# A change to a kernel

A Trainium2 kernel in raw Bass. Each change is traced through the code before it is run; then its result is given, and at the end why.

## The kernel

This version passes the check below. Parts that the changes do not touch are left out, as marked.

~~~python
from contextlib import ExitStack
import concourse.bass as bass
from concourse import mybir
fp32 = mybir.dt.float32
fp32r = mybir.dt.float32r
bf16 = mybir.dt.bfloat16
i32 = mybir.dt.int32
u32 = mybir.dt.uint32
u16 = mybir.dt.uint16
ALU = mybir.AluOpType
ACT = mybir.ActivationFunctionType
AX = mybir.AxisListType
EPS = 1e-5
MASKED = -3.0e38
def rep(ap, dim, n):
    shape = list(ap.shape)
    shape[dim] = n
    return ap.broadcast_to(shape)
def vit_tower(nc, x, ln1_g, ln1_b, w_proj, b_proj, ln2_g, ln2_b, cls_token, pos_emb,
              wq_t, bq, wk_t, bk, wv_t, bv, router_w, router_b, w1, b1, w2, b2, ln_g, ln_b, out):
    IMAGES, PATCHES, PD = x.shape
    ED = w_proj.shape[1]
    L = PATCHES + 1
    PER = 128 // L
    P = 112
    TILES = -(-IMAGES // PER)
    LIVE_LAST = (IMAGES - PER * (TILES - 1)) * L
    PC = PD // 128
    EC = ED // 128
    E, _, HID = w1.shape
    HC = HID // 128
    CAP = int(IMAGES * L * 1.5 / E)
    JT = -(-CAP // P)
    SLOTS = JT * P
    COLS = E * JT
    EARLY = 16
    Q = 2 * TILES
    HALF = PD // 2
    WAYS = 16
    SHIFTS = [28, 24, 20, 16, 12, 8, 4, 0]
    XB_N = 4
    SKIP = 4096
    assert IMAGES * L + PER * L < SKIP
    assert Q + 2 < 64 and P <= 128
    KEYS = TILES * P
    ctx = ExitStack()
    with ctx:
        def sb(name, shape, dt=fp32):
            return ctx.enter_context(nc.sbuf_tensor(name, shape, dt))
        def sem(name):
            return ctx.enter_context(nc.semaphore(name))
        XW = 2 * ED + 1
        GC = 2 * ED
        x2_rows = nc.dram_tensor("x2_rows", [(Q + 2) * 128, XW], fp32, kind="Internal").ap()
        sums = nc.dram_tensor("sums", [1 + E * SLOTS, ED], fp32, kind="Internal").ap()
# ... lines 56 to 90 left out
        w2r = stage[:, EC * HID:2 * EC * HID].rearrange("p (k o) -> p k o", k=HC)
        rows = sb("rows", [P, max(3 * JT * ED, Q * (P + COLS) // 2)])
        sm, prev, fin = (rows[:, k * JT * ED:(k + 1) * JT * ED].rearrange("p (j f) -> p j f", j=JT) for k in range(3))
        ohlo = rows[:, 0:Q * P // 2].bitcast(bf16).rearrange("p (q c k) -> p q c k", c=P, k=2)
        ohhi = rows[:, Q * P // 2:Q * (P + COLS) // 2].bitcast(bf16).rearrange("p (q c k) -> p q c k", c=COLS, k=2)
        scratch128 = sb("scratch", [128, 14 * ED])
        scratch = scratch128[0:P, :]
        zero = sb("zero", [P, XW])
        keys = scratch128[:, 0:KEYS]
        wqs = scratch128[:, 0:EC * ED].rearrange("p (c e) -> p c e", c=EC)
        wks = scratch128[:, EC * ED:2 * EC * ED].rearrange("p (c e) -> p c e", c=EC)
        bqrep = scratch128[:, 2 * EC * ED:2 * EC * ED + EC * P].rearrange("p (c r) -> p c r", c=EC)
        vrepa = scratch[:, 0:EARLY * 128].rearrange("p (t m) -> p t m", m=128)
        vrepb = scratch[:, KEYS:KEYS + (TILES - EARLY) * 128].rearrange("p (t m) -> p t m", m=128)
        xstat = sb("xstat", [P, 2, 6])
        xmv = sb("xmv", [P, 2])
        zstat = sb("zstat", [P, 6])
        zmv = sb("zmv", [P, 2])
        z2 = sb("z2", [P, ED])
# ... lines 110 to 130 left out
        H = held[:, 0:TILES * ED].rearrange("p (t f) -> p t f", t=TILES)
        xg = held[:, :].rearrange("p (s j f) -> p s j f", s=XB_N, j=JT)
        LG = sb("LG", [P, E, TILES])
# ... lines 134 to 139 left out
        dl = sb("dl", [P, TILES])
        ed = sb("ed", [P, TILES])
# ... lines 142 to 144 left out
        V = sb("V", [P, E, TILES])
        V2 = sb("V2", [P, E, TILES])
        pidx = sb("pidx", [128, 1], i32)
        NR = len(SHIFTS)
        wayi = sb("wayi", [128, 1], i32)
        magic = sb("magic", [128, 1])
        wsh = sb("wsh", [128, NR], i32)
        step2 = sb("step2", [128, NR + 1], i32)
        cand = sb("cand", [128, NR + 1], i32)
        rest = sb("rest", [128, NR], i32)
        thr = cand[:, NR:NR + 1]
        cnt = sb("cnt", [128, 1])
        won = sb("won", [128, 1], bf16)
# ... lines 158 to 174 left out
        iorow = sb("iorow", [P, P])
        locen = sb("locen", [P, P])
# ... lines 177 to 186 left out
        lotab = sb("lotab", [P, P, 2], bf16)
        hitab = sb("hitab", [P, COLS, 2], bf16)
        gidx = sb("gidx", [P, COLS], u32)
        didx = sb("didx", [P, COLS], u32)
        WS = EC * HID
        HB = 4 * WS
        XB = HB + 4 * SLOTS
# ... lines 194 to 200 left out
        junk = wproj.rearrange("p c e -> p (c e)")[:, 0:KEYS // 2].bitcast(bf16)
# ... lines 202 to 211 left out
        pz = ctx.enter_context(nc.psum_tensor("pz", [128, 2, 512], fp32))
        pall = ctx.enter_context(nc.psum_tensor("pall", [128, 6, 512], fp32))
        def bank(b):
            return pz[:, b, :] if b < 2 else pall[:, b - 2, :]
        def over_ways(a, b, of=None):
            of = V if of is None else of
            return rep(of[:, :, a:b].rearrange("p e (t a) -> p t e a", a=1), 3, WAYS)
        def by_pair(a, n):
            return rep(a.rearrange("p (q a k) -> p q a k", a=1, k=2), 2, n)
        def each_pair(tab, n):
            return rep(tab.rearrange("p (a c) k -> p a c k", a=1), 1, n)
        c_w = sem("c_w"); c_g = sem("c_g"); c_a = sem("c_a"); c_l = sem("c_l")
        c_pool = sem("c_pool"); c_dve = sem("c_dve"); c_idx = sem("c_idx"); c_pe = sem("c_pe")
# ... lines 225 to 236 left out
        t_sb = sem("t_sb"); v_sb = sem("v_sb"); s_ps = sem("s_ps"); s_msk = sem("s_msk"); s_nm0 = sem("s_nm0")
        s_nmx = sem("s_nmx")
        p_ok = sem("p_ok"); pT_ps = sem("pT_ps"); pT_sb = sem("pT_sb"); o_ps = sem("o_ps")
        r_inv = sem("r_inv"); g_h = sem("g_h"); g_st = sem("g_st"); g_mv = sem("g_mv")
        g_rs0 = sem("g_rs0"); g_rs = sem("g_rs"); g_nb = sem("g_nb"); x2_ok = sem("x2_ok")
        x2_out = [sem("x2_out0"), sem("x2_out1")]
        x2T_ps = sem("x2T_ps"); x2T_sb = sem("x2T_sb"); l_ps = sem("l_ps"); l_sb = sem("l_sb")
        d_seq = sem("d_seq")
        r_dl = sem("r_dl"); r_ed = sem("r_ed"); r_V = sem("r_V"); r_VT = sem("r_VT"); r_key = sem("r_key"); r_rep = sem("r_rep")
        r_won = sem("r_won"); r_tab = sem("r_tab")
        r_n = sem("r_n"); r_pick = sem("r_pick"); r_thr = sem("r_thr"); r_ge = sem("r_ge"); r_pos = sem("r_pos")
        r_lo = sem("r_lo"); r_val = sem("r_val"); r_list = sem("r_list"); r_idx = sem("r_idx")
        w1_in = [sem("w1_in0"), sem("w1_in1")]; w2_in = [sem("w2_in0"), sem("w2_in1")]
        w1_hi = sem("w1_hi"); w1_lo = sem("w1_lo"); w2_hi = sem("w2_hi"); w2_lo = sem("w2_lo")
        g_col = sem("g_col"); y_k = sem("y_k"); yt_sb = sem("yt_sb")
        g_in = [[sem(f"g_in{a}_{b}") for b in range(JT)] for a in range(XB_N)]
        p_in = [sem(f"p_in{b}") for b in range(JT)]
        gT_ps = sem("gT_ps"); x_hi = sem("x_hi"); x_lo = sem("x_lo"); h_hi = sem("h_hi")
        h_lo = sem("h_lo"); u_ps = sem("u_ps"); u_sb = sem("u_sb")
# ... lines 256 to 262 left out
        def live(t):
            return not isinstance(t, int) or 0 <= t < TILES
        def need(eng, s, n):
            if not isinstance(n, int) or n > 0:
                eng.wait_ge(s, n)
        ROOTS = [[(0, JT)]] * (E - 1) + [[(a, a + 2) for a in range(0, JT, 2)]]
        def roots(e, j):
            return e + 1 + (j // 2 if e == E - 1 else 0)
        turn = {}
        def plain(eng, *waits):
            for w, n in waits:
                need(eng, w, n)
            if not isinstance(waits[0][1], int):
                if eng.engine not in turn:
                    turn[eng.engine] = sem(f"turn_{len(turn)}")
                eng.sem_inc(turn[eng.engine], 1)
        N_W, N_G, N_A, N_L = 16 * 4, 16 * 4 * PER, 16 * 8, 16 * 4
        SKEW = 6
        STEPS = TILES + SKEW
        def pipeline(eng, step, lo_, hi_, first=0):
            assert (hi_ - lo_) % 4 == 0
            for i in range(first, lo_):
                step(i, i % 4)
            with eng.Fori(0, (hi_ - lo_) // 4) as j:
                for k in range(4):
                    step(j * 4 + lo_ + k, (lo_ + k) % 4)
            for i in range(hi_, STEPS):
                step(i, i % 4)
        def at(t):
            return t if isinstance(t, int) else bass.ds(t, 1)
        def tile_of(buf, t):
            if isinstance(t, int):
                return buf[:, t, :]
            return buf[:, bass.ds(t, 1), :].rearrange("p a f -> p (a f)")
        def col(buf, t):
            return buf[:, t:t + 1] if isinstance(t, int) else buf[:, bass.ds(t, 1)]
        @block.sync
        def _(sp):
            def load_x(t, slot):
                n = min(PER, IMAGES - PER * t) if isinstance(t, int) else PER
                for m in range(PER):
                    if m < n:
                        src = x[PER * t + m] if isinstance(t, int) else \
                            x[bass.ds(t * PER + m, 1)].rearrange("a r f -> (a r) f")
                        sp.dma_start(xin[m * L + 1:(m + 1) * L, slot, :], src).then_inc(x_in[slot], 16)
# ... lines 308 to 310 left out
            def store_gates(a, b):
                for k in range(2):
                    sp.dma_start(gate_v[:, k, a:b], gate[:, k, a:b], allow_slow_non_contiguous=True).then_inc(g_col, 16)
# ... lines 314 to 316 left out
            def load(done, dst_, src):
                sp.dma_start(dst_, src).then_inc(done, 16)
# ... lines 319 to 369 left out
            HALF_H, HALF_K = HID // 2, HC // 2
            def load_w1(e, h):
                cols = slice(h * HALF_H, (h + 1) * HALF_H)
                sp.dma_start(w1r[:, :, cols], w1[e].rearrange("(c p) h -> p c h", p=128)[:, :, cols])\
                    .then_inc(w1_in[h], 16)
            def load_w2(e, h):
                ks = slice(h * HALF_K, (h + 1) * HALF_K)
                sp.dma_start(w2r[:, ks, :], w2[e].rearrange("(k p) o -> p k o", p=128)[:, ks, :])\
                    .then_inc(w2_in[h], 16)
# ... lines 379 to 388 left out
            def store_sums(e):
                sp.wait_ge(y_sb, (e + 1) * JT)
                sp.dma_start(sums_v[:, e * JT:(e + 1) * JT, :], sm[:, :, :]).then_inc(s_out, 16)
# ... lines 392 to 409 left out
        def _(act):
            def load(done, dst_, src):
                nc.scalar.dma_start(dst_, src).then_inc(done, 16)
# ... lines 413 to 415 left out
            load(c_w, bproj[:, :], b_proj)
            act.wait_ge(c_pool, 1)
            nc.scalar.copy(ones2[:, :], onesrow[:, 0:P])
            def norm_x(t, slot):
                need(act, x_nb, t + 1)
                need(act, xT_ps, t)
                nc.scalar.activation(xn, xin[:, slot, :], ACT.Identity, bias=rs[:, 0, 2:3],
                                     scale=rs[:, 0, 1:2]).then_inc(x_n, 1)
            def high_x(t):
                need(act, xT_ps, t + 1)
                need(act, z_ps, t)
                nc.scalar.copy(xnTh.rearrange("p (b r) -> p b r", b=2), pz[:, :, 0:3 * P]).then_inc(xT_sb, 1)
            act.wait_ge(c_w, N_W)
            for c in range(PC):
# ... lines 430 to 434 left out
            def step(i, slot):
# ... lines 436 to 438 left out
                if live(t):
                    need(act, x2T_ps, t + 1)
                    need(act, l_ps, t)
                    nc.scalar.copy(x2T[:, :], bank(3)[:, 256:256 + EC * P]).then_inc(x2T_sb, 1)
                t = i + 1
                if live(t):
                    high_x(t)
                if isinstance(i, int) and i == 0:
                    act.wait_ge(c_wT, 2)
                    nc.scalar.copy(wqs[:, :, :], bank(3)[:, 0:EC * ED].rearrange("p (c e) -> p c e", c=EC)).then_inc(c_ws, 1)
                    nc.scalar.copy(wks[:, :, :], bank(4)[:, 0:EC * ED].rearrange("p (c e) -> p c e", c=EC)).then_inc(c_ws, 1)
                t = i - 3
                if live(t):
                    need(act, pT_ps, t + 1)
                    need(act, o_ps, t)
                    nc.scalar.copy(probT[:, :], bank(5)[0:P, 128:128 + P]).then_inc(pT_sb, 1)
                t = i - 2
                if live(t):
# ... lines 457 to 463 left out
                if live(t):
                    plain(act, (x1T_ps, t - 1), (h_nb, t + 1))
                    nc.scalar.activation(x1[:, odd, :], tile_of(H, t), ACT.Identity, bias=rs[:, 2, 2:3],
                                         scale=rs[:, 2, 1:2]).then_inc(x1_ok, 1)
                t = i - 5
                if live(t):
# ... lines 470 to 473 left out
                if live(t):
                    plain(act, (z_2, t + 1), (z_rs, t + 1))
                    nc.scalar.activation(tile_of(H, t), z2[:, :], ACT.Copy, scale=rs[:, 1, 1:2]).then_inc(z_sc, 1)
                if isinstance(i, int) and i == 1:
                    act.wait_ge(c_qk, 1)
                    nc.scalar.copy(wqk[:, :, :], bank(3)[:, 0:EC * ED].rearrange("p (c e) -> p c e", c=EC)).then_inc(c_tv, 1)
                    nc.scalar.copy(tb[:, :], bank(4)[:, 0:EC]).then_inc(c_tv, 1)
                    nc.scalar.copy(wv[:, :, ED], bank(4)[:, EC:2 * EC]).then_inc(c_tv, 1)
                    nc.scalar.copy(bvb[:, ED:ED + 1], bank(4)[0:P, 2 * EC:2 * EC + 1]).then_inc(c_tv, 1)
                t = i + 2
                if live(t):
                    norm_x(t, (slot + 2) % 4)
                t = i - 4
                if live(t):
                    plain(act, (x2T_ps, t - 1), (x2_out[par], 16 * (t // 2) if isinstance(t, int) else (t - par) * 8),
                          (g_nb, t + 1))
                    nc.scalar.activation(x2[:, par, :], tile_of(H, t), ACT.Identity, bias=rs[:, 3, 2:3],
                                         scale=rs[:, 3, 1:2]).then_inc(x2_ok, 1)
                t = i - 1
                if live(t):
                    need(act, x1T_ps, t + 1)
                    need(act, s_ps, t - 1)
                    nc.scalar.copy(x1T[:, odd, :], bank(6)[:, 0:EC * P]).then_inc(x1T_sb, 1)
                t = i - 2
                if live(t):
                    need(act, s_nmx, t + 1)
                    need(act, pT_ps, t)
                    need(act, g_h, t - 1)
                    nc.scalar.activation(prob[:, :], masked[:, :], ACT.Exp, bias=nmax[:, 0:1], scale=1.0 / ED,
                                         accum_out=psumr[:, par:par + 1]).then_inc(p_ok, 1)
                if isinstance(i, int) and i == TILES + 2:
                    act.wait_ge(r_dl, 1)
                    nc.scalar.activation(ed[:, 0:EARLY], dl[:, 0:EARLY], ACT.Exp).then_inc(r_ed, 1)
            pipeline(act, step, 6, 18)
            act.wait_ge(r_V, 1)
            nc.scalar.copy(vrepa.rearrange("p t (e w) -> p t e w", w=WAYS), over_ways(0, EARLY)).then_inc(r_rep, 1)
            act.wait_ge(r_dl, 2)
            nc.scalar.activation(ed[:, EARLY:TILES], dl[:, EARLY:TILES], ACT.Exp).then_inc(r_ed, 1)
            act.wait_ge(r_VT, 1)
            nc.scalar.copy(keys[:, 0:8 * P].rearrange("p (b r) -> p b r", b=2), pz[:, :, 0:4 * P]).then_inc(r_key, 1)
            nc.scalar.copy(keys[:, 8 * P:16 * P].rearrange("p (b r) -> p b r", b=2), pall[:, 0:2, 0:4 * P])\
                .then_inc(r_key, 1)
            act.wait_ge(r_VT, 2)
            nc.scalar.copy(keys[:, 16 * P:19 * P], pall[:, 2, 0:3 * P]).then_inc(r_key, 1)
            act.wait_ge(c_pool, 4)
            nc.scalar.copy(hitab[:, :, :], rep(iorow[:, 0:COLS].rearrange("p (c a) -> p c a", a=1), 2, 2)).then_inc(r_tab, 1)
            nc.scalar.copy(lotab[:, :, :], rep(locen[:, :].rearrange("p (c a) -> p c a", a=1), 2, 2)).then_inc(r_tab, 1)
            act.wait_ge(c_l, N_L)
            def w1_high(e, pr):
                act.wait_ge(w1_in[pr // 2], 16 * (e + 1))
                need(act, u_ps, (e - 1) * HC + 2 * pr + 2)
                cols = slice(pr * 256, (pr + 1) * 256)
                nc.scalar.copy(w1h[:, :, cols], w1r[:, :, cols]).then_inc(w1_hi, 1)
            def w2_high(e, pr):
                act.wait_ge(w2_in[pr // 2], 16 * (e + 1))
                need(act, y_k, (e - 1) * HC + 2 * pr + 2)
                ks = slice(2 * pr, 2 * pr + 2)
                nc.scalar.copy(w2h[:, ks, :], w2r[:, ks, :]).then_inc(w2_hi, 1)
            def x_high(e):
                act.wait_ge(gT_ps, e + 1)
                nc.scalar.copy(xgh[:, e % 2, :, :], pall[:, 4:6, 0:SLOTS]).then_inc(x_hi, 1)
            def gelu(e, k):
                u = e * HC + k
                act.wait_ge(u_ps, u + 1)
                need(act, h_lo, u - 1)
                nc.scalar.activation(hr[:, k % 2, :], bank(k % 2)[:, 0:SLOTS], ACT.Gelu,
                                     bias=col(b1t, u)).then_inc(u_sb, 1)
            def y_transposed(e):
                act.wait_ge(y_k, (e + 1) * HC)
                need(act, y_ps, 2 * e)
                for o in range(EC):
                    nc.scalar.activation(yT[:, o, :], pall[:, 2 * (e % 2) + o, 0:SLOTS], ACT.Identity,
                                         bias=col(b2t, e * EC + o)).then_inc(yt_sb, 1)
            def h_high(e, k):
                act.wait_ge(u_sb, e * HC + k + 1)
                nc.scalar.copy(hh[:, k % 2, :], hr[:, k % 2, :]).then_inc(h_hi, 1)
            for pr in range(2):
                w1_high(0, pr)
                w2_high(0, pr)
            nc.scalar.activation(warm[:, :], ed[:, 0:1], ACT.Gelu)
            x_high(0)
            for e in range(E):
                for k in range(HC):
                    gelu(e, k)
                    h_high(e, k)
                    if k == 0 and e > 0:
                        y_transposed(e - 1)
                    if k == 5 and e + 1 < E:
# ... lines 562 to 568 left out
        def _(pe):
            pe.wait_ge(c_pool, 1)
            pe.wait_ge(c_w, N_W)
            pe.wait_ge(c_dve, 1)
# ... lines 573 to 576 left out
            def turn_x(t):
                need(pe, x_n, t + 1)
                need(pe, xT_lo, t)
                for c in range(PC):
                    m = nc.tensor.transpose(bank(c // 3)[:, (c % 3) * P:(c % 3 + 1) * P],
                                            xn[:, c * 128:(c + 1) * 128], ident[0:P, 0:P])
                m.then_inc(xT_ps, 1)
# ... lines 584 to 693 left out
            pipeline(pe, step, 9, 21)
            pe.wait_ge(r_rep, 1)
            for t in range(EARLY):
                m = nc.tensor.transpose(bank(t // 4)[:, t % 4 * P:(t % 4 + 1) * P], vrepa[:, t, :], ident[0:P, 0:P])
            m.then_inc(r_VT, 1)
            for t in range(TILES - EARLY):
                if t % 3 == 0:
                    pe.wait_ge(r_rep, 2 + t // 3)
                m = nc.tensor.transpose(bank(4 + t // 3)[:, t % 3 * P:(t % 3 + 1) * P], vrepb[:, t, :], ident[0:P, 0:P])
                if t % 3 == 2:
                    m.then_inc(r_VT, 1)
            pe.wait_ge(r_key, 4)
            pe.wait_ge(c_pool, 4)
            for r in range(NR):
                pe.wait_ge(r_won, r + 1)
                nc.tensor.matmul(bank(r % 2)[:, 0:1], grp[:, :], won[:, :], start=True, stop=True).then_inc(r_n, 1)
            pe.wait_ge(r_pick, 1)
            nc.tensor.matmul(bank(2)[0:P, 0:E], onesf[:, 0:P], thrrow[:, :], start=True, stop=True).then_inc(r_thr, 1)
            pe.wait_ge(r_ge, 1)
            gev = ge[:, :, :, :].rearrange("p e s t -> p (e s t)")
            n = 2 * E * TILES
# ... lines 715 to 728 left out
            def gathered(e):
                need(pe, y_sb, (e - 1) * JT)
                need(pe, x_lo, e)
                for j in range(JT):
                    pe.wait_ge(g_in[e % XB_N][j], 16 * (e // XB_N + 1))
                    for c in range(EC):
                        m = nc.tensor.transpose(pall[:, 4 + c, j * P:(j + 1) * P],
                                                xg[:, e % XB_N, j, c * 128:(c + 1) * 128], ident[0:P, 0:P])
                m.then_inc(gT_ps, 1)
# ... lines 738 to 751 left out
            def project(e, k):
                if k == 0:
                    need(pe, yt_sb, EC * (e - 1))
                if k % 2 == 0:
                    pe.wait_ge(w2_lo, 4 * e + k // 2 + 1)
                pe.wait_ge(h_lo, e * HC + k + 1)
                for o in range(EC):
                    for n, (w, hs) in enumerate(((w2h, hh), (w2h, hl), (w2l, hh))):
                        m = nc.tensor.matmul(pall[:, 2 * (e % 2) + o, 0:SLOTS], w[:, k, o * 128:(o + 1) * 128],
                                             hs[:, k % 2, :], start=(k == 0 and n == 0),
                                             stop=(k == HC - 1 and n == 2))
                m.then_inc(y_k, 1)
            def by_slot(e):
                pe.wait_ge(yt_sb, EC * (e + 1))
                if e + 1 < E:
                    pe.wait_ge(x_lo, e + 2)
                for j in range(JT):
                    for o in range(EC):
                        at_ = (j % 2) * ED + o * 128
                        m = nc.tensor.transpose(pall[0:P, 4 + j // 2, at_:at_ + 128],
                                                yT[:, o, j * P:(j + 1) * P], ident[:, :])
                    if j % 2:
                        m.then_inc(y_ps, 1)
# ... lines 775 to 790 left out
        def _(dve):
            V_ = nc.vector
# ... lines 793 to 801 left out
            def link(inst):
                nonlocal seq
                seq += 1
                inst.then_inc(d_seq, 1)
                dve.wait_ge(d_seq, seq)
            def search_tables():
                V_.memset(magic[:, :], 2.0 ** 23)
                dve.wait_ge(c_idx, 1)
                link(V_.tensor_scalar(wayi[:, :], pidx[:, :], WAYS - 1, None, ALU.bitwise_and))
                link(V_.tensor_scalar(wsh[:, 0:1], wayi[:, :], 4, None, ALU.min))
                for r in range(1, NR):
                    V_.tensor_scalar(wsh[:, r:r + 1], wayi[:, :], SHIFTS[r], None, ALU.logical_shift_left)
                link(V_.tensor_scalar(cand[:, 0:1], wsh[:, 0:1], SHIFTS[0], None, ALU.logical_shift_left))
                for r in range(NR):
                    m = V_.scalar_tensor_tensor(step2[:, r + 1:r + 2], magic[:, :].bitcast(i32), SHIFTS[r],
                                                wsh[:, r:r + 1] if r else cand[:, 0:1],
                                                ALU.logical_shift_left, ALU.bitwise_xor)
                link(m)
                link(V_.tensor_tensor(step2[:, 1:NR], step2[:, 1:NR], wsh[:, 1:NR], ALU.bitwise_xor))
            search_tables()
            dve.wait_ge(c_w, N_W)
            dve.wait_ge(c_pool, 1)
            V_.tensor_copy(ln1bb[:, :, :], rep(ln1b[:, :].rearrange("p (c a) -> p c a", a=1), 2, 2)).then_inc(c_dve, 1)
            def stats_x(t, slot):
                need(dve, x_mv, t)
                if isinstance(t, int):
                    n = sum(min(PER, IMAGES - PER * s) for s in range(slot, t + 1, 4))
                    dve.wait_ge(x_in[slot], 16 * n)
                else:
                    dve.wait_ge(x_in[slot], (t - slot + 4) * (48 // 4))
                for hlf in range(2):
                    m = V_.bn_stats(xstat[:, hlf, :], xin[:, slot, hlf * HALF:(hlf + 1) * HALF])
                m.then_inc(x_st, 1)
            def aggr_x(t):
                plain(dve, (x_st, t + 1), (x_nb, t))
                V_.bn_aggr(xmv[:, :], xstat[:, :, :].rearrange("p a b -> p (a b)")).then_inc(x_mv, 1)
            def low_x(t):
                need(dve, xT_sb, t + 1)
                V_.tensor_tensor(xnTl.rearrange("p (b r) -> p b r", b=2), pz[:, :, 0:3 * P],
                                 xnTh.bitcast(fp32).rearrange("p (b r) -> p b r", b=2),
                                 ALU.subtract).then_inc(xT_lo, 1)
# ... lines 843 to 853 left out
            V_.tensor_tensor(zb[:, :], zb[:, :], zbh[:, :].bitcast(fp32), ALU.subtract).then_inc(c_zb, 1)
            V_.tensor_scalar(zbm[:, :], zbh[:, :].bitcast(fp32), ident[0:2, 0:1], None, ALU.mult).then_inc(c_zb, 1)
            dve.wait_ge(c_zb, 4)
            V_.scalar_tensor_tensor(zbias[:, :], zb[:, :], ident[0:2, 1:2], zbm[:, :], ALU.mult, ALU.add)\
# ... lines 858 to 862 left out
            def over_e(a):
                return a.rearrange("p e t -> p t e")
            def per_tile(a):
                return rep(a.rearrange("p (a t) -> p a t", a=1), 1, E)
            def best(a, b, k):
# ... lines 868 to 879 left out
                else:
                    V_.tensor_tensor(dl[:, a:b], m12[:, 1, a:b], m12[:, 0, a:b], ALU.subtract).then_inc(r_dl, 1)
            def gates(a, b, n):
                dve.wait_ge(r_ed, n)
                link(V_.tensor_scalar(dl[:, a:b], ed[:, a:b], 1.0, None, ALU.add))
                link(V_.reciprocal(gate[:, 0, a:b], dl[:, a:b]))
# ... lines 886 to 889 left out
                if a:
                    for h in range(2):
                        c, d = a + 3 * h, a + 3 * h + 3
                        V_.tensor_tensor(vrepb[:, 3 * h:3 * h + 3, :].rearrange("p t (e w) -> p t e w", w=WAYS),
                                         over_ways(c, d), over_ways(c, d, V2), ALU.add).then_inc(r_rep, 1)
                    dve.wait_ge(r_rep, 3)
                V_.tensor_tensor(V[:, :, a:b], V[:, :, a:b], V2[:, :, a:b], ALU.add).then_inc(r_V, 1)
            def step(i, slot):
                par = slot % 2
# ... lines 899 to 932 left out
                if live(t):
                    if isinstance(t, int) and t == 0:
                        dve.wait_ge(c_tv, 4)
                        dve.wait_ge(c_pool, 2)
                    need(dve, v_ps, t + 1)
                    need(dve, o_ps, t - 1)
# ... lines 939 to 975 left out
                if isinstance(i, int) and i == 5:
                    dve.wait_ge(c_pool, 4)
                    V_.tensor_copy(code[:, :].bitcast(u16), codef[:, :])
                if isinstance(i, int) and i in (TILES, TILES + 1):
                    dve.wait_ge(l_sb, EARLY)
                    best(0, EARLY, i - TILES)
                if isinstance(i, int) and i == TILES + 3:
                    gates(0, EARLY, 1)
            pipeline(dve, step, 6, 18)
            dve.wait_ge(l_sb, TILES)
            for k in range(2):
                best(EARLY, TILES, k)
            gates(EARLY, TILES, 2)
            BIG = 1.5 * 2.0 ** 23
            V_.tensor_scalar(hibase[:, :], f12[:, :, :].rearrange("p k t -> p (k t)"), -float(JT), BIG + JT * E,
                             ALU.mult, ALU.add)
            dve.wait_ge(r_VT, 3)
            V_.tensor_copy(keys[:, 19 * P:22 * P], pall[:, 3, 0:3 * P]).then_inc(r_key, 1)
            dve.wait_ge(r_key, 4)
            for r, sh in enumerate(SHIFTS):
                link(V_.tensor_scalar(junk, keys, cand[:, r:r + 1].bitcast(fp32), None, ALU.is_ge, ALU.add,
                                      accum_out=cnt[:, 0:1]))
                V_.tensor_scalar(won[:, :], cnt[:, 0:1], CAP - 0.5, None, ALU.is_ge).then_inc(r_won, 1)
                link(V_.tensor_tensor(rest[:, r:r + 1], cand[:, r:r + 1], step2[:, r + 1:r + 2], ALU.bitwise_xor))
                dve.wait_ge(r_n, r + 1)
                link(V_.scalar_tensor_tensor(cand[:, r + 1:r + 2], bank(r % 2)[:, 0:1].bitcast(i32), sh,
                                             rest[:, r:r + 1], ALU.logical_shift_left, ALU.bitwise_xor))
            V_.tensor_scalar(thrrow[:, :], pick[:, :], thr.bitcast(fp32), None, ALU.mult).then_inc(r_pick, 1)
            dve.wait_ge(r_thr, 1)
            thre = rep(bank(2)[0:P, 0:E].rearrange("p (e a) -> p e a", a=1), 2, TILES)
            V_.tensor_tensor(ge[:, :, 0, :], V[:, :, :], thre, ALU.is_gt)
            V_.tensor_tensor(ge[:, :, 1, :], V[:, :, :], thre, ALU.is_equal).then_inc(r_ge, 1)
            dve.wait_ge(r_pos, 1)
            n = 2 * E * TILES
            link(V_.tensor_tensor_scan(tincl[:, :], keep0[:, :, :].rearrange("p e t -> p (e t)"),
                                       bank(4)[0:P, 0:n], 0.0, ALU.mult, ALU.add))
# ... lines 1012 to 1023 left out
            link(V_.tensor_tensor(hib[:, :], hib[:, :], hibase[:, :], ALU.subtract))
            dve.wait_ge(r_tab, 2)
            link(V_.tensor_tensor(ohhi, by_pair(hi[:, :], COLS), each_pair(hitab[:, :, :], Q // 2), ALU.is_equal))
            V_.tensor_tensor(ohval[:, :, :, :], ohhi, by_pair(code[:, :], COLS), ALU.mult).then_inc(r_val, 1)
            link(V_.scalar_tensor_tensor(lo[:, :], hib[:, :], -float(P), s12f, ALU.mult, ALU.add))
            for h in range(2):
                qs = slice(h * Q // 4, (h + 1) * Q // 4)
                V_.tensor_tensor(ohlo[:, qs, :, :], by_pair(lo[:, h * Q // 2:(h + 1) * Q // 2], P),
                                 each_pair(lotab[:, :, :], Q // 4), ALU.is_equal).then_inc(r_lo, 1)
            V_.scalar_tensor_tensor(prow[:, :, :], f12[:, :, :], -float(SLOTS), s12[:, :, :], ALU.mult, ALU.add)
            V_.tensor_scalar(held2[:, :, :], s12[:, :, :], 0.0, None, ALU.not_equal)
# ... lines 1035 to 1043 left out
            V_.tensor_tensor(ohval2[:, :, :, :], ohhi, by_pair(code2[:, :, :].rearrange("p k t -> p (k t)"), COLS),
                             ALU.mult).then_inc(r_part, 1)
            def w1_low(e, pr):
                dve.wait_ge(w1_hi, 4 * e + pr + 1)
                cols = slice(pr * 256, (pr + 1) * 256)
                V_.tensor_tensor(w1l[:, :, cols], w1r[:, :, cols], w1h[:, :, cols].bitcast(fp32), ALU.subtract)\
                    .then_inc(w1_lo, 1)
            def w2_low(e, pr):
                dve.wait_ge(w2_hi, 4 * e + pr + 1)
                ks = slice(2 * pr, 2 * pr + 2)
                V_.tensor_tensor(w2l[:, ks, :], w2r[:, ks, :], w2h[:, ks, :].bitcast(fp32), ALU.subtract)\
                    .then_inc(w2_lo, 1)
# ... lines 1056 to 1072 left out
            def h_low(e, k):
                dve.wait_ge(h_hi, e * HC + k + 1)
                V_.tensor_tensor(hl[:, k % 2, :], hr[:, k % 2, :], hh[:, k % 2, :].bitcast(fp32), ALU.subtract)\
                    .then_inc(h_lo, 1)
            def x_low(e):
                dve.wait_ge(x_hi, e + 1)
                V_.tensor_tensor(xgl[:, e % 2, :, :], pall[:, 4:6, 0:SLOTS], xgh[:, e % 2, :, :].bitcast(fp32),
                                 ALU.subtract).then_inc(x_lo, 1)
            def row_sum(e, j):
# ... lines 1082 to 1088 left out
                if e == 0:
                    V_.tensor_scalar(sm[:, j, :], ps, gate_col, None, ALU.mult).then_inc(y_sb, 1)
                else:
                    dve.wait_ge(p_in[j], 16 * e)
                    V_.scalar_tensor_tensor(sm[:, j, :], ps, gate_col, prev[:, j, :], ALU.mult, ALU.add).then_inc(y_sb, 1)
            def row_stats(e, j):
                n = e * JT + j
                dve.wait_ge(y_sb, n + 1)
                need(dve, f_mv, n - j)
                V_.bn_stats(fstat[:, j, :], sm[:, j, :]).then_inc(f_st, 1)
            def row_mean(e, j):
                dve.wait_ge(f_st, e * JT + j + 1)
                need(dve, f_ok, e * JT)
                V_.bn_aggr(fmv[:, j, :], fstat[:, j, :]).then_inc(f_mv, 1)
            def row_diff(e, j):
                dve.wait_ge(f_mv, e * JT + j + 1)
                if j == 0:
                    need(dve, o_out, 16 * JT * e)
                V_.scalar_tensor_tensor(fin[:, j, :], sm[:, j, :], fmv[:, j, 0:1], lng[:, :],
                                        ALU.subtract, ALU.mult).then_inc(f_d, 1)
            def row_final(e, j):
                dve.wait_ge(f_d, e * JT + j + 1)
                dve.wait_ge(f_rs, roots(e, j))
                V_.scalar_tensor_tensor(fin[:, j, :], fin[:, j, :], frs[:, 1, j:j + 1], xg[:, e % XB_N, j, ED:GC],
                                        ALU.mult, ALU.add).then_inc(f_ok, 1)
# ... lines 1114 to 1157 left out
        def _(pool):
            G = nc.gpsimd
            p_seq = sem("p_seq")
            seq = 0
            def link(inst):
                nonlocal seq
                seq += 1
                inst.then_inc(p_seq, 1)
                pool.wait_ge(p_seq, seq)
# ... lines 1167 to 1170 left out
            G.affine_select(out=ident[:, :], in_=ident[:, :], compare_op=ALU.not_equal, fill=1.0, base=0,
                            pattern=[[-1, 128]], channel_multiplier=1).then_inc(c_pool, 1)
            link(G.memset(amask[:, :], MASKED))
            for m in range(PER):
# ... lines 1175 to 1181 left out
            G.affine_select(out=amask[:, :], in_=amask[:, :], compare_op=ALU.not_equal, fill=MASKED, base=0,
                            pattern=[[-1, P]], channel_multiplier=1).then_inc(c_pool, 1)
            pool.wait_ge(c_pool, 2)
            def rstd(slot, mv, ready, n, mid, done):
                plain(pool, (ready, n))
                G.tensor_scalar(rs[:, slot, 0:1], mv[:, 1:2], EPS, None, ALU.add).then_inc(mid, 1)
                need(pool, mid, n)
                G.tensor_tensor(rs[:, slot, 1:2], rs[:, slot, 0:1], neghalf[:, :], ALU.pow).then_inc(done, 1)
            def scaled(slot, mv, ready, n, mid, done, nb):
                rstd(slot, mv, ready, n, mid, done)
                plain(pool, (done, n))
                G.tensor_scalar(rs[:, slot, 2:3], mv[:, 0:1], rs[:, slot, 1:2], -1.0, ALU.mult, ALU.mult).then_inc(nb, 1)
            def scale_x(t):
                need(pool, x_n, t)
                scaled(0, xmv, x_mv, t + 1, x_rs0, x_rs, x_nb)
            for t in range(3):
                scale_x(t)
            def masks_table():
# ... lines 1200 to 1211 left out
                G.affine_select(out=pick[:, :], in_=onesf[:, 0:E], compare_op=ALU.is_equal, fill=0.0, base=0,
                                pattern=[[-WAYS, E]], channel_multiplier=1).then_inc(c_pool, 1)
            def live_table():
                link(G.memset(valid[:, :], 1.0))
                G.affine_select(out=valid[:, TILES - 1:TILES], in_=valid[:, TILES - 1:TILES], compare_op=ALU.is_gt,
                                fill=0.0, base=LIVE_LAST, pattern=[[0, 1]], channel_multiplier=-1)
                G.affine_select(out=valid[:, 0:TILES - 1], in_=valid[:, 0:TILES - 1], compare_op=ALU.is_gt,
                                fill=0.0, base=PER * L, pattern=[[0, TILES - 1]], channel_multiplier=-1)
                link(G.memset(keep0[:, :, :], 1.0))
                G.memset(keep0[:, :, 0:1], 0.0)
            def index_table():
                f = dict(allow_small_or_imprecise_dtypes=True)
                G.iota(erev[:, :, :], [[-1, E], [0, TILES]], base=E, channel_multiplier=0, **f)
                G.iota(iorow[:, :], [[1, P]], base=0, channel_multiplier=0, **f)
                link(G.iota(locen[:, :], [[1, P]], base=0, channel_multiplier=0, **f))
                G.tensor_scalar(locen[:, :], locen[:, :], 1.0, -(P - 1) / 2.0, ALU.mult, ALU.add)
                G.iota(codef[:, :], [[128, 2], [256, TILES]], base=66 * 128, channel_multiplier=1, **f).then_inc(c_pool, 1)
            def step(i, slot):
                t = i - 1
# ... lines 1231 to 1250 left out
                if live(t):
                    scale_x(t)
                t = i - 5
                if live(t):
                    if isinstance(t, int) and t == 0:
                        pool.wait_ge(c_l, N_L)
                    need(pool, x2_ok, t + 1)
                    G.tensor_tensor(tile_of(H, t), tile_of(H, t), lnb[:, :], ALU.add).then_inc(hb, 1)
            pipeline(pool, step, 7, 19)
            pool.wait_ge(r_idx, 1)
            for par in range(2):
                pool.wait_ge(x2_out[par], 16 * (TILES // 2))
            pool.wait_ge(s_fill, 48)
            pool.wait_ge(g_col, 64)
            pool.wait_ge(h_out, 16 * TILES)
            pool.wait_ge(o_pre, 16 * TILES)
            def gather(e):
                for j in range(JT):
                    k = e * JT + j
                    pool.indirect_dma_start(
                        xg[:, e % XB_N, j, :], None, x2_rows,
                        bass.IndirectOffsetOnAxis(ap=gidx[:, k:k + 1], axis=0)).then_inc(g_in[e % XB_N][j], 16)
            def gather_sums(e):
                pool.wait_ge(s_out, 16 * e)
                for j in range(JT):
                    k = e * JT + j
                    pool.indirect_dma_start(
                        prev[:, j, :], None, sums[0:1 + e * SLOTS, :],
                        bass.IndirectOffsetOnAxis(ap=sidx[:, k:k + 1], axis=0)).then_inc(p_in[j], 16)
            def root(e, g):
                a, b = ROOTS[e][g]
                pool.wait_ge(f_mv, e * JT + b)
                G.tensor_scalar(frs[:, 0, a:b], fmv[:, a:b, 1], EPS, None, ALU.add).then_inc(f_rs0, 1)
                pool.wait_ge(f_rs0, e + 1 + g)
                G.tensor_tensor(frs[:, 1, a:b], frs[:, 0, a:b], rep(neghalf[:, :], 1, b - a), ALU.pow).then_inc(f_rs, 1)
            def scatter(e):
                need(pool, o_out, 16 * JT * e)
                for j in range(JT):
                    k = e * JT + j
                    n = min(P, CAP - j * P)
                    pool.wait_ge(f_ok, k + 1)
                    pool.indirect_dma_start(
                        out, bass.IndirectOffsetOnAxis(ap=didx[0:n, k:k + 1], axis=0), fin[0:n, j, :], None,
                        bounds_check=IMAGES * L - 1, oob_is_err=False).then_inc(o_out, 16)
# ... lines 1295 to 1309 left out
def kernel(**inputs):
# ... lines 1311 to 1314 left out
    B, C, S, _ = a["x"].shape
    ED = a["L0_tok_W_proj"].shape[1]
    n = round((a["L0_tok_pos_emb"].shape[1] - 1) ** 0.5)
    p = S // n
    E, D, HID = a["L0_ffn_w1"].shape
# ... lines 1320 to 1336 left out
    ins = [nc.dram_tensor(k, v_.shape, mybir.dt.from_np(v_.dtype), kind="ExternalInput").ap()
           for k, v_ in arrays.items()]
    out = nc.dram_tensor("out", (B * (n * n + 1), ED), fp32, kind="ExternalOutput").ap()
# ... lines 1340 to 1343 left out
~~~

## The check

Each version is built for the chip and then run in the instruction-level simulator with its race detector on. The run must end, and the outputs must be finite and agree with the reference within bounds. A version can fail by a data race, a semaphore race, a deadlock, NaN or inf, wrong values, a read of memory that it has not written, or a refusal by the build. The simulator fills memory that was never written with NaN and refuses most reads of bytes that still belong to an earlier tile.

## Change 1, to the kernel above

~~~diff
--- before.py
+++ after.py
@@ -97,6 +97,16 @@
         scratch = scratch128[0:P, :]
         zero = sb("zero", [P, XW])
         keys = scratch128[:, 0:KEYS]
+        A_TILES = 2 * CAP // (PER * L)
+        A_COLS = A_TILES * P
+        assert A_TILES * PER * L == 2 * CAP and A_COLS % 2 == 0
+        keysa = sb("keysa", [128, A_COLS])
+        keysa_live = keysa[:, :].rearrange("p (t r) -> p t r", t=A_TILES)[:, :, 0:PER * L]
+        junka = sb("junka", [128, A_TILES * PER * L], bf16)
+        junka_v = junka[:, :].rearrange("p (t r) -> p t r", t=A_TILES)
+        canda = sb("canda", [128, 1])
+        canda0 = sb("canda0", [128, 1])
+        signs = sb("signs", [128, 1])
         wqs = scratch128[:, 0:EC * ED].rearrange("p (c e) -> p c e", c=EC)
         wks = scratch128[:, EC * ED:2 * EC * ED].rearrange("p (c e) -> p c e", c=EC)
         bqrep = scratch128[:, 2 * EC * ED:2 * EC * ED + EC * P].rearrange("p (c r) -> p c r", c=EC)
@@ -243,7 +253,8 @@
         x2T_ps = sem("x2T_ps"); x2T_sb = sem("x2T_sb"); l_ps = sem("l_ps"); l_sb = sem("l_sb")
         d_seq = sem("d_seq")
         r_dl = sem("r_dl"); r_ed = sem("r_ed"); r_V = sem("r_V"); r_VT = sem("r_VT"); r_key = sem("r_key"); r_rep = sem("r_rep")
-        r_won = sem("r_won"); r_tab = sem("r_tab")
+        r_won = sem("r_won"); r_ka = sem("r_ka"); r_odd = sem("r_odd"); r_cand = sem("r_cand"); r_ca = sem("r_ca")
+        r_sgn = sem("r_sgn"); r_all = sem("r_all"); r_tab = sem("r_tab")
         r_n = sem("r_n"); r_pick = sem("r_pick"); r_thr = sem("r_thr"); r_ge = sem("r_ge"); r_pos = sem("r_pos")
         r_lo = sem("r_lo"); r_val = sem("r_val"); r_list = sem("r_list"); r_idx = sem("r_idx")
         w1_in = [sem("w1_in0"), sem("w1_in1")]; w2_in = [sem("w2_in0"), sem("w2_in1")]
@@ -505,20 +516,6 @@
                     act.wait_ge(r_dl, 1)
                     nc.scalar.activation(ed[:, 0:EARLY], dl[:, 0:EARLY], ACT.Exp).then_inc(r_ed, 1)
             pipeline(act, step, 6, 18)
-            act.wait_ge(r_V, 1)
-            nc.scalar.copy(vrepa.rearrange("p t (e w) -> p t e w", w=WAYS), over_ways(0, EARLY)).then_inc(r_rep, 1)
-            act.wait_ge(r_dl, 2)
-            nc.scalar.activation(ed[:, EARLY:TILES], dl[:, EARLY:TILES], ACT.Exp).then_inc(r_ed, 1)
-            act.wait_ge(r_VT, 1)
-            nc.scalar.copy(keys[:, 0:8 * P].rearrange("p (b r) -> p b r", b=2), pz[:, :, 0:4 * P]).then_inc(r_key, 1)
-            nc.scalar.copy(keys[:, 8 * P:16 * P].rearrange("p (b r) -> p b r", b=2), pall[:, 0:2, 0:4 * P])\
-                .then_inc(r_key, 1)
-            act.wait_ge(r_VT, 2)
-            nc.scalar.copy(keys[:, 16 * P:19 * P], pall[:, 2, 0:3 * P]).then_inc(r_key, 1)
-            act.wait_ge(c_pool, 4)
-            nc.scalar.copy(hitab[:, :, :], rep(iorow[:, 0:COLS].rearrange("p (c a) -> p c a", a=1), 2, 2)).then_inc(r_tab, 1)
-            nc.scalar.copy(lotab[:, :, :], rep(locen[:, :].rearrange("p (c a) -> p c a", a=1), 2, 2)).then_inc(r_tab, 1)
-            act.wait_ge(c_l, N_L)
             def w1_high(e, pr):
                 act.wait_ge(w1_in[pr // 2], 16 * (e + 1))
                 need(act, u_ps, (e - 1) * HC + 2 * pr + 2)
@@ -529,6 +526,36 @@
                 need(act, y_k, (e - 1) * HC + 2 * pr + 2)
                 ks = slice(2 * pr, 2 * pr + 2)
                 nc.scalar.copy(w2h[:, ks, :], w2r[:, ks, :]).then_inc(w2_hi, 1)
+            act.wait_ge(r_V, 1)
+            nc.scalar.copy(vrepa.rearrange("p t (e w) -> p t e w", w=WAYS), over_ways(0, EARLY)).then_inc(r_rep, 1)
+            act.wait_ge(r_dl, 2)
+            nc.scalar.activation(ed[:, EARLY:TILES], dl[:, EARLY:TILES], ACT.Exp).then_inc(r_ed, 1)
+            nc.scalar.activation(signs[:, :], canda0[:, :], ACT.Sign)
+            act.wait_ge(r_VT, 1)
+            nc.scalar.activation(keysa[:, :].rearrange("p (b r) -> p b r", b=2), pz[:, :, 0:A_COLS // 2], ACT.Copy,
+                                 scale=2.0 ** 64).then_inc(r_ka, 1)
+            nc.scalar.copy(keys[:, 8 * P:16 * P].rearrange("p (b r) -> p b r", b=2), pall[:, 0:2, 0:4 * P])\
+                .then_inc(r_key, 1)
+            act.wait_ge(r_VT, 2)
+            nc.scalar.copy(keys[:, 16 * P:19 * P], pall[:, 2, 0:3 * P]).then_inc(r_key, 1)
+            nc.scalar.copy(keys[:, 0:8 * P].rearrange("p (b r) -> p b r", b=2), pz[:, :, 0:4 * P]).then_inc(r_all, 1)
+            def signs_of(r):
+                act.wait_ge(r_cand, r + 1)
+                need(act, r_sgn, r)
+                nc.scalar.activation(canda[:, :], cand[:, r:r + 1].bitcast(fp32), ACT.Copy, scale=2.0 ** 64).then_inc(r_ca, 1)
+                act.wait_ge(r_ca, r + 1)
+                need(act, r_won, r)
+                nc.scalar.activation(junka_v, keysa_live, ACT.Sign, bias=canda[:, 0:1], scale=-1.0,
+                                     accum_out=signs[:, 0:1]).then_inc(r_sgn, 1)
+            act.wait_ge(r_odd, 1)
+            for r in range(NR - 1):
+                signs_of(r)
+                if r >= 3:
+                    (w2_high if r % 2 == 0 else w1_high)(0, (r - 3) // 2)
+            act.wait_ge(c_pool, 4)
+            nc.scalar.copy(hitab[:, :, :], rep(iorow[:, 0:COLS].rearrange("p (c a) -> p c a", a=1), 2, 2)).then_inc(r_tab, 1)
+            nc.scalar.copy(lotab[:, :, :], rep(locen[:, :].rearrange("p (c a) -> p c a", a=1), 2, 2)).then_inc(r_tab, 1)
+            act.wait_ge(c_l, N_L)
             def x_high(e):
                 act.wait_ge(gT_ps, e + 1)
                 nc.scalar.copy(xgh[:, e % 2, :, :], pall[:, 4:6, 0:SLOTS]).then_inc(x_hi, 1)
@@ -547,9 +574,6 @@
             def h_high(e, k):
                 act.wait_ge(u_sb, e * HC + k + 1)
                 nc.scalar.copy(hh[:, k % 2, :], hr[:, k % 2, :]).then_inc(h_hi, 1)
-            for pr in range(2):
-                w1_high(0, pr)
-                w2_high(0, pr)
             nc.scalar.activation(warm[:, :], ed[:, 0:1], ACT.Gelu)
             x_high(0)
             for e in range(E):
@@ -702,7 +726,8 @@
                 m = nc.tensor.transpose(bank(4 + t // 3)[:, t % 3 * P:(t % 3 + 1) * P], vrepb[:, t, :], ident[0:P, 0:P])
                 if t % 3 == 2:
                     m.then_inc(r_VT, 1)
-            pe.wait_ge(r_key, 4)
+            pe.wait_ge(r_key, 3)
+            pe.wait_ge(r_all, 1)
             pe.wait_ge(c_pool, 4)
             for r in range(NR):
                 pe.wait_ge(r_won, r + 1)
@@ -811,7 +836,9 @@
                 link(V_.tensor_scalar(wsh[:, 0:1], wayi[:, :], 4, None, ALU.min))
                 for r in range(1, NR):
                     V_.tensor_scalar(wsh[:, r:r + 1], wayi[:, :], SHIFTS[r], None, ALU.logical_shift_left)
-                link(V_.tensor_scalar(cand[:, 0:1], wsh[:, 0:1], SHIFTS[0], None, ALU.logical_shift_left))
+                V_.memset(canda0[:, :], 0.0)
+                V_.tensor_scalar(cand[:, 0:1], wsh[:, 0:1], SHIFTS[0], None, ALU.logical_shift_left).then_inc(r_cand, 1)
+                dve.wait_ge(r_cand, 1)
                 for r in range(NR):
                     m = V_.scalar_tensor_tensor(step2[:, r + 1:r + 2], magic[:, :].bitcast(i32), SHIFTS[r],
                                                 wsh[:, r:r + 1] if r else cand[:, 0:1],
@@ -991,15 +1018,23 @@
                              ALU.mult, ALU.add)
             dve.wait_ge(r_VT, 3)
             V_.tensor_copy(keys[:, 19 * P:22 * P], pall[:, 3, 0:3 * P]).then_inc(r_key, 1)
-            dve.wait_ge(r_key, 4)
+            dve.wait_ge(r_key, 3)
             for r, sh in enumerate(SHIFTS):
-                link(V_.tensor_scalar(junk, keys, cand[:, r:r + 1].bitcast(fp32), None, ALU.is_ge, ALU.add,
-                                      accum_out=cnt[:, 0:1]))
-                V_.tensor_scalar(won[:, :], cnt[:, 0:1], CAP - 0.5, None, ALU.is_ge).then_inc(r_won, 1)
+                if r < NR - 1:
+                    link(V_.tensor_scalar(junk[:, A_COLS:KEYS], keys[:, A_COLS:KEYS], cand[:, r:r + 1].bitcast(fp32), None,
+                                          ALU.is_ge, ALU.add, accum_out=cnt[:, 0:1]))
+                    dve.wait_ge(r_sgn, r + 1)
+                    V_.tensor_scalar(won[:, :], cnt[:, 0:1], 2.0, signs[:, 0:1], ALU.mult, ALU.is_ge).then_inc(r_won, 1)
+                else:
+                    dve.wait_ge(r_all, 1)
+                    link(V_.tensor_scalar(junk, keys, cand[:, r:r + 1].bitcast(fp32), None, ALU.is_ge, ALU.add,
+                                          accum_out=cnt[:, 0:1]))
+                    V_.tensor_scalar(won[:, :], cnt[:, 0:1], CAP - 0.5, None, ALU.is_ge).then_inc(r_won, 1)
                 link(V_.tensor_tensor(rest[:, r:r + 1], cand[:, r:r + 1], step2[:, r + 1:r + 2], ALU.bitwise_xor))
                 dve.wait_ge(r_n, r + 1)
-                link(V_.scalar_tensor_tensor(cand[:, r + 1:r + 2], bank(r % 2)[:, 0:1].bitcast(i32), sh,
-                                             rest[:, r:r + 1], ALU.logical_shift_left, ALU.bitwise_xor))
+                V_.scalar_tensor_tensor(cand[:, r + 1:r + 2], bank(r % 2)[:, 0:1].bitcast(i32), sh,
+                                        rest[:, r:r + 1], ALU.logical_shift_left, ALU.bitwise_xor).then_inc(r_cand, 1)
+                dve.wait_ge(r_cand, r + 2)
             V_.tensor_scalar(thrrow[:, :], pick[:, :], thr.bitcast(fp32), None, ALU.mult).then_inc(r_pick, 1)
             dve.wait_ge(r_thr, 1)
             thre = rep(bank(2)[0:P, 0:E].rearrange("p (e a) -> p e a", a=1), 2, TILES)
@@ -1257,6 +1292,9 @@
                     need(pool, x2_ok, t + 1)
                     G.tensor_tensor(tile_of(H, t), tile_of(H, t), lnb[:, :], ALU.add).then_inc(hb, 1)
             pipeline(pool, step, 7, 19)
+            pool.wait_ge(r_ka, 1)
+            ki = keysa[:, :].bitcast(i32)
+            G.tensor_scalar(ki, ki, 1, None, ALU.bitwise_or).then_inc(r_odd, 1)
             pool.wait_ge(r_idx, 1)
             for par in range(2):
                 pool.wait_ge(x2_out[par], 16 * (TILES // 2))
~~~

### Trace

1. Hunks in order.
 - Allocations: `keysa`, `junka`, `canda`, `canda0`, `signs`.
 - Semaphores: `r_ka`, `r_odd`, `r_cand`, `r_ca`, `r_sgn`, `r_all`.
 - ACT: the tail block moves below `w1_high`/`w2_high`. It gains a scaled copy from `pz`, a Sign warm-up, seven `signs_of` rounds and the four first-expert weight copies, with `hitab`/`lotab` after them. The old copy loop goes.
 - PE: `r_key` 4 becomes `r_key` 3 plus `r_all` 1.
 - DVE: `canda0` memset, `r_cand` in place of `link` on `cand`, rounds 0 to 6 count only columns from `A_COLS`, round 7 counts all.
 - Pool: `bitwise_or` with 1 on `keysa` after the pipeline.

2. Sizes. The key copies end at `22 * P`, so TILES=22, and P=112 gives KEYS=2464. The `48 // 4` wait gives PER=3. A square patch count with 128//L=3 and 3L≤112 gives L=37. E*WAYS=128 gives E=8. With 64 images CAP=int(2368*1.5/8)=444, JT=4. A_TILES=888//111=8, and 8*111=888=2*CAP, so the assert holds. A_COLS=896 is even. 65 or 66 images would give CAP 450 or 457 and fail the assert; 64 is the count for which the constants fit. This rests on inference, since the shapes are not printed.

3. Space. `keysa` adds 3584 bytes, `junka` 1776, the three columns a little more: about 5.4 KiB with padding. The total cannot be formed because many allocations are left out.

4. Shapes. `pz[:, :, 0:448]` is 2x448, and `keysa` viewed as b=2 is 2x448. Tiles 0 to 3 sit in bank 0 and 4 to 7 in bank 1, each at a multiple of 112, which matches the `keys[:, 0:8 * P]` order. `keysa_live` is 8x111, as is `junka_v`.

5. Is the count right? Signs sum to lt - gt, where lt+gt=888 when no tie exists, so signs = 888-2gt. `2*cnt >= signs` is then cnt+gt >= 444, the same decision as `CAP - 0.5`. The omitted 112th row of each tile is padding; if its value is zero it counts only against a zero candidate, which wins anyway: the tail alone gives cnt=1568 at candidate 0, provided keys are non-negative.

6. Ties. Rounds 0 to 6 have candidates with bits no lower than 4. A key with bit 0 set cannot equal such a candidate, and key>=cand is the same as (key|1)>cand for non-negative keys. Both sides are multiplied by 2**64 exactly for normal values; the largest candidate, 4<<28 (2.0), becomes 2**65, in range. A zero key becomes bit pattern 1 after the OR. Against candidate zero it may give -1 or 0; signs is then at most 0 and the round is still won. Against a subnormal candidate the scaled candidate is a normal positive number, so +1 is right. Round 7, where bit 0 matters, uses the full unmodified `keys`. The values hold.

7. Key area. `keys[:, 0:8*P]` overlaps `vrepa`. The late copy stands after `act.wait_ge(r_VT, 2)`, and the PE transposes reading `vrepa` end at r_VT 1. `vrepb` begins at KEYS and is disjoint. Who overwrites banks 0 and 1? The group matmul into `bank(r % 2)`, behind `pe.wait_ge(r_all, 1)`, which the last ACT read of `pz` increments. The scaled copy is earlier in ACT's strict FIFO.

8. r_key. Increments: ACT twice, DVE once, total 3. Both waiters ask for 3. No wait remains at 4. DVE's tail columns 896 to 2463 are exactly those three copies. Round 7 also waits r_all.

9. signs_of, first trip: r_cand 1 comes from `search_tables`; `canda` written, r_ca 1 awaited, then Sign, r_sgn 1. DVE waits r_sgn 1, computes `won`, r_won 1, then `cand[:,1]`, r_cand 2. Middle trip r=3: r_sgn 3 protects `canda`, r_won 3 shows that DVE has read `signs` of round 2. Last trip r=6: r_cand 7, r_sgn 6, r_won 6. DVE's final r_cand wait is 9, with one initial and eight loop increments. Counts agree and every increment has one engine as source.

10. Is the warm-up write of `signs` ordered with round 0's? The later awaited r_ca 1 belongs to a following ACT instruction, and the queue is strict FIFO. `canda0` is memset before DVE's first r_dl increment, and ACT waits r_dl 2 before reading it.

11. `search_tables`: the `link` on `cand[:,0:1]` became an increment and an own wait on r_cand 1. It still follows the `wsh` columns and precedes `step2`, so the guarded reads remain guarded.

12. Deadlock across the exchange? Pool waits r_ka before r_idx; ACT posts r_ka after r_VT 1, which needs r_rep 1, independent of Pool's tail. r_odd then frees ACT. The r_tab pair now follows the rounds; DVE asks for r_tab 2 only after round 7, and ACT's last round needs nothing later from DVE.

13. Weight copies: r=3 w1 pair 0, r=4 w2 pair 0, r=5 w1 pair 1, r=6 w2 pair 1. All four occur, each with `w1_in[0]` or `w2_in[0]` at 16. Could SP hold the first load until after the search? The SP lines are left out. The old ACT order had no wait on the search before these copies, so the destinations were already written beside it; the load's own condition cannot be read.

14. Operands. The `won` instruction takes immediate 2.0 and one fp32 pointer scalar, legal. Sign takes a [128,1] bias and an fp32 accumulator, legal. The Pool OR is SBUF to SBUF, int32 in and out, in place. Each core handles its own partitions. The Trainium skill does not say whether Pool accepts a 32-bit bitwise op, so this is the main open point for the build. ACT reads it behind `act.wait_ge(r_odd, 1)`.

15. Weighing. No printed line gives a race, a miscount or a wrong value. The riskiest new access is ACT's read of `keysa` after Pool's in-place OR, closed by `act.wait_ge(r_odd, 1)`. Remaining doubt is the Pool bitwise instruction at build, then the hidden weight-load condition as a hang. The forecast is a pass.

Verdict before the run: it passes the check (chance of passing: 66 in 100).

### Result

The version was refused by the build.

~~~text
AssertionError: tensor_scalar on nc.gpsimd: op0=bitwise_or and op1=bypass must each be one of bypass, add, subtract, mult, max, min, is_equal, is_gt, is_ge, is_le, is_lt, the Pool engine's TENSOR_SCALAR op set (neuron-cc: NCC_IXCG966 "Instruction engine check failed (Pool)"; a bit-vector op pair is a Vector-engine-only form there, NCC_IBIR766). not_equal and the bit-vector ops run on nc.vector.tensor_scalar; divide, pow, mod and abs_max on neither engine's tensor_scalar
  line 1378, in kernel: vit_tower(nc, *ins, out)
  line 1192, in vit_tower: @block.gpsimd
  line 1297, in _: G.tensor_scalar(ki, ki, 1, None, ALU.bitwise_or).then_inc(r_odd, 1)
~~~

## Trying a fix

Step 14 had named this open point: `G.tensor_scalar(ki, ki, 1, None, ALU.bitwise_or)`, line 1297, uses op0=bitwise_or, which Pool's TENSOR_SCALAR set excludes (NCC_IXCG966). The OR must run on `nc.vector`, after r_ka 1 and before r_odd 1. DVE's key block suits; no other printed Pool line uses a bit-vector op.

~~~diff
--- before.py
+++ after.py
@@ -1019,4 +1019,7 @@
             dve.wait_ge(r_VT, 3)
             V_.tensor_copy(keys[:, 19 * P:22 * P], pall[:, 3, 0:3 * P]).then_inc(r_key, 1)
+            dve.wait_ge(r_ka, 1)
+            ki = keysa[:, :].bitcast(i32)
+            V_.tensor_scalar(ki, ki, 1, None, ALU.bitwise_or).then_inc(r_odd, 1)
             dve.wait_ge(r_key, 3)
             for r, sh in enumerate(SHIFTS):
@@ -1293,7 +1296,4 @@
                     G.tensor_tensor(tile_of(H, t), tile_of(H, t), lnb[:, :], ALU.add).then_inc(hb, 1)
             pipeline(pool, step, 7, 19)
-            pool.wait_ge(r_ka, 1)
-            ki = keysa[:, :].bitcast(i32)
-            G.tensor_scalar(ki, ki, 1, None, ALU.bitwise_or).then_inc(r_odd, 1)
             pool.wait_ge(r_idx, 1)
             for par in range(2):
~~~

The Vector engine already runs an int32 `bitwise_and` with an immediate, so the form should build. ACT posts r_ka without needing the search, and DVE then posts r_odd before its first r_sgn wait, so no cycle arises. Counts and space stay unchanged. Remaining risks are an access ordering on `signs` or tiny values under Sign in the simulator, and the left-out weight-load conditions. These weigh less than the traced agreement. Chance of passing: 82 in 100.

The patched version passed the check.

The run confirms that the patched version builds and passes the check; it was not run on a chip. The patch cures the fault, since the same in-place OR stands on an engine that accepts it. What it gives up is the OR's place off Vector's queue: `r_odd`, and so ACT's first Sign round, now also stands behind `dve.wait_ge(r_VT, 3)` and Vector's key copy. The split count and its ACT half are kept.

## Why change 1 failed

The deciding rule comes from the message: the build compares each op of a Pool `tensor_scalar` with a fixed list, and bit-vector ops belong to Vector. The int32 view, the shape and the waits have no part in that. Before the change no printed Pool line met the rule's edge: the printed `G.tensor_scalar` calls used only add and mult.

On a chip. The build refuses this version, so no program exists and nothing reaches a chip.

The trace in hindsight. Step 14 is where the forecast was lost. It checked memory space, dtype and partitions of "The Pool OR", then left the op itself as "the main open point for the build". Step 15 kept it as a remaining doubt and forecast a pass.

The printed code did give a pointer. Every printed bitwise or shift op in the kernel before the change, such as `V_.tensor_scalar(wayi[:, :], pidx[:, :], WAYS - 1, None, ALU.bitwise_and)`, stands on Vector. The Trainium skill's GPSIMD Engine Reference also says that the ordinary elementwise path there computes in fp32, with an all-integer 32-bit `TENSOR_TENSOR` add as its stated exact case. That made an integer OR on Pool a first-rank suspect.

Step 15 also put an ordering question first: `act.wait_ge(r_odd, 1)` does order ACT's read of `keysa`, as it says, but cannot make the producer legal. Steps 8, 9 and 12, on the counts and the exchange, hold, and the patched version relies on them with Vector in Pool's place.

To carry over. When a change puts a `tensor_scalar` on Pool, check each ALU op against Pool's own op set before tracing any semaphores; bit-vector ops belong on Vector. An engine's first use of an op in the kernel should weigh heavily in the forecast if no line or page confirms it.
